# FFN down-projection column sums: dedicated scratch buffers and a new schedule on the vector engine

A Trainium2 kernel in raw Bass, reviewed for correctness before it was run.

## The reference

~~~python
import numpy as np
import jax
import jax.numpy as jnp
def _softmax(x, axis=-1):
    return jax.nn.softmax(x, axis=axis)
def _gelu(x):
    return jax.nn.gelu(x, approximate=True)
def _silu(x):
    return jax.nn.silu(x)
def _sigmoid(x):
    return jax.nn.sigmoid(x)
def _layernorm(x, axis=-1, eps=1e-05):
    m = jnp.mean(x, axis=axis, keepdims=True)
    v = jnp.var(x, axis=axis, keepdims=True)
    return (x - m) / jnp.sqrt(v + eps)
def _scatter_add(tgt, idx, src, axis=0):
    return tgt.at[idx].add(src)
def _segment_sum(src, seg, n):
    return jax.ops.segment_sum(src, seg, n)
kernel_name = 'mk_decoder_postln_d1_seqx_r8_411870'
def setup_inputs(seed: int=0):
    np.random.seed(seed)
    _w = jnp.asarray
    def _rec_inputs():
        import jax
        import jax.numpy as jnp
        _rk = jax.random.key(seed)
        x = 7.22e-05 + 1 * jax.random.normal(jax.random.fold_in(_rk, 1), (16, 128, 256), jnp.float32)
        _lenS = 128 - jax.random.randint(jax.random.fold_in(_rk, 7), (16,), 0, max(1, 128 // 4) + 1, jnp.int32)
        _lenS2 = 128 - jax.random.randint(jax.random.fold_in(_rk, 8), (16,), 0, max(1, 128 // 4) + 1, jnp.int32)
        _ctx_1024P = jax.random.normal(jax.random.fold_in(_rk, 11), (16, 16, 128), jnp.float32)
        _ctx_1024c = jax.random.dirichlet(jax.random.fold_in(_rk, 511), 0.3 * jnp.ones((16,), jnp.float32), (16, 128))
        _ctx_1024t = jnp.einsum('bsk,bkd->bsd', _ctx_1024c, _ctx_1024P)
        _ctx_1024t = _ctx_1024t * jax.lax.rsqrt(jnp.mean(jnp.square(_ctx_1024t)) + 1e-12) * 0.953939
        ctx_1024 = -1.39393e-06 + 0.999914 * (_ctx_1024t + 0.3 * jax.random.normal(jax.random.fold_in(_rk, 611), (16, 128, 128), jnp.float32))
        fside_BxSx2_0 = jax.random.uniform(jax.random.fold_in(_rk, 12), (16, 128, 2), jnp.float32, 0.0, 0.999707)
        return (x, ctx_1024, fside_BxSx2_0)
    x, ctx_1024, fside_BxSx2_0 = _rec_inputs()
    def _L0_attn_setup():
        import jax, jax.numpy as jnp
        import numpy as np
        EPS = 1e-05
        def _rmsnorm(x, eps=EPS):
            return x * jax.lax.rsqrt(jnp.mean(x * x, axis=-1, keepdims=True) + eps)
        def _bitlinear(x, w):
            xn = _rmsnorm(x)
            s = 127.0 / jnp.clip(jnp.max(jnp.abs(xn), axis=-1, keepdims=True), 1e-05, None)
            xq = jnp.clip(jnp.round(xn * s), -128.0, 127.0) / s
            xq = xn + jax.lax.stop_gradient(xq - xn)
            ws = 1.0 / jnp.clip(jnp.mean(jnp.abs(w)), 1e-05, None)
            wq = jnp.clip(jnp.round(w * ws), -1.0, 1.0) / ws
            wq = w + jax.lax.stop_gradient(wq - w)
            return jnp.einsum('bld,od->blo', xq, wq)
        def _hgrn_scan(i, f):
            def combine(a, b):
                fa, ia = a
                fb, ib = b
                return (fa * fb, ia * fb + ib)
            _, h = jax.lax.associative_scan(combine, (f, i), axis=2)
            return h
        def _forward(hidden_states, Wi, Wf, Wg, Wo, g_norm_weight, num_heads=1):
            b, l, d = hidden_states.shape
            i = _bitlinear(hidden_states, Wi)
            f = jax.nn.sigmoid(_bitlinear(hidden_states, Wf))
            i = jax.nn.silu(i) * (1.0 - f)
            i = i.reshape(b, l, num_heads, -1).transpose(0, 2, 1, 3)
            f = f.reshape(b, l, num_heads, -1).transpose(0, 2, 1, 3)
            h = _hgrn_scan(i, f)
            h = h.transpose(0, 2, 1, 3).reshape(b, l, d)
            g = _bitlinear(hidden_states, Wg)
            o = _rmsnorm(g) * g_norm_weight * (h * jax.nn.sigmoid(h))
            return _bitlinear(o, Wo)
        key = jax.random.key(seed)
        ks = jax.random.split(key, 5)
        B, L, D = (4, 256, 256)
        gain = 2 ** (-2.5) * (6.0 / (2 * D)) ** 0.5
        def w(k):
            return jax.random.uniform(k, (D, D), jnp.float32, -gain, gain)
        return {'hidden_states': jax.random.normal(ks[0], (B, L, D), jnp.float32), 'Wi': w(ks[1]), 'Wf': w(ks[2]), 'Wg': w(ks[3]), 'Wo': w(ks[4]), 'g_norm_weight': jnp.ones((D,), jnp.float32)}
    _L0_attn_all = _L0_attn_setup()
    _L0_attn_in = {k: v for k, v in _L0_attn_all.items() if k in ('Wi', 'Wf', 'Wg', 'Wo', 'g_norm_weight')}
    del _L0_attn_all
    def _L0_xattn_setup():
        import jax, jax.numpy as jnp
        import numpy as np
        DIM = 256
        CTX_DIM = 128
        N_HEADS = 32
        HEAD_DIM = DIM // N_HEADS
        POS_DIM = 2
        B, N, CTXN = (2, 256, 256)
        ROPE_BASE = 10000.0
        def apply_axial_rope(x, pos):
            b, n, h, d = x.shape
            p = pos.shape[-1]
            dpa = d // p
            half = dpa // 2
            freqs = ROPE_BASE ** (-jnp.arange(half, dtype=x.dtype) / half)
            ang = pos[..., :, None] * freqs
            cos = jnp.cos(ang)[:, :, None, :, :]
            sin = jnp.sin(ang)[:, :, None, :, :]
            xr = x.reshape(b, n, h, p, half, 2)
            x1, x2 = (xr[..., 0], xr[..., 1])
            out = jnp.stack([x1 * cos - x2 * sin, x1 * sin + x2 * cos], axis=-1)
            return out.reshape(b, n, h, d)
        key = jax.random.key(seed)
        ks = jax.random.split(key, 8)
        x = jax.random.normal(ks[0], (B, N, DIM), jnp.float32)
        ctx = jax.random.normal(ks[1], (B, CTXN, CTX_DIM), jnp.float32)
        pos_map = jax.random.uniform(ks[2], (B, N, POS_DIM), jnp.float32)
        ctx_pos_map = jax.random.uniform(ks[3], (B, CTXN, POS_DIM), jnp.float32)
        Wq = jax.random.normal(ks[4], (DIM, DIM), jnp.float32) / np.sqrt(DIM)
        Wkv = jax.random.normal(ks[5], (CTX_DIM, 2 * DIM), jnp.float32) / np.sqrt(CTX_DIM)
        Wout = jax.random.normal(ks[6], (DIM, DIM), jnp.float32) / np.sqrt(DIM)
        bout = jnp.zeros((DIM,), jnp.float32)
        return {'x': x, 'ctx': ctx, 'pos_map': pos_map, 'ctx_pos_map': ctx_pos_map, 'Wq': Wq, 'Wkv': Wkv, 'Wout': Wout, 'bout': bout}
    _L0_xattn_all = _L0_xattn_setup()
    _L0_xattn_in = {k: v for k, v in _L0_xattn_all.items() if k in ('Wq', 'Wkv', 'Wout', 'bout')}
    del _L0_xattn_all
    def _L0_ffn_setup():
        import jax, jax.numpy as jnp
        import numpy as np
        EPS = 1e-05
        def _quant_weight(w):
            scale = jnp.mean(jnp.abs(w)) + EPS
            wq = jnp.clip(jnp.round(w / scale), -1.0, 1.0)
            return (wq, scale)
        def _quant_act(x):
            s = jnp.max(jnp.abs(x), axis=-1, keepdims=True) / 127.0 + EPS
            xq = jnp.clip(jnp.round(x / s), -128.0, 127.0)
            return (xq, s)
        def _qlinear(x, w):
            wq, ws = _quant_weight(w)
            xq, xs = _quant_act(x)
            y = jnp.einsum('bsi,oi->bso', xq, wq)
            return y * xs * ws
        key = jax.random.key(seed)
        k1, k2, k3, k4 = jax.random.split(key, 4)
        H, I = (256, 1024)
        x = jax.random.normal(k1, (4, 512, H), dtype=jnp.float32)
        w_gate = jax.random.normal(k2, (I, H), dtype=jnp.float32) * (1.0 / np.sqrt(H))
        w_up = jax.random.normal(k3, (I, H), dtype=jnp.float32) * (1.0 / np.sqrt(H))
        w_down = jax.random.normal(k4, (H, I), dtype=jnp.float32) * (1.0 / np.sqrt(I))
        return {'x': x, 'w_gate': w_gate, 'w_up': w_up, 'w_down': w_down}
    _L0_ffn_all = _L0_ffn_setup()
    _L0_ffn_in = {k: v for k, v in _L0_ffn_all.items() if k in ('w_gate', 'w_up', 'w_down')}
    del _L0_ffn_all
    return {'x': x, 'ctx_1024': ctx_1024, 'fside_BxSx2_0': fside_BxSx2_0, 'L0_attn_Wi': _L0_attn_in['Wi'], 'L0_attn_Wf': _L0_attn_in['Wf'], 'L0_attn_Wg': _L0_attn_in['Wg'], 'L0_attn_Wo': _L0_attn_in['Wo'], 'L0_attn_g_norm_weight': _L0_attn_in['g_norm_weight'], 'L0_xattn_Wq': _L0_xattn_in['Wq'], 'L0_xattn_Wkv': _L0_xattn_in['Wkv'], 'L0_xattn_Wout': _L0_xattn_in['Wout'], 'L0_xattn_bout': _L0_xattn_in['bout'], 'L0_ffn_w_gate': _L0_ffn_in['w_gate'], 'L0_ffn_w_up': _L0_ffn_in['w_up'], 'L0_ffn_w_down': _L0_ffn_in['w_down']}
def reference(x, ctx_1024, fside_BxSx2_0, L0_attn_Wi, L0_attn_Wf, L0_attn_Wg, L0_attn_Wo, L0_attn_g_norm_weight, L0_xattn_Wq, L0_xattn_Wkv, L0_xattn_Wout, L0_xattn_bout, L0_ffn_w_gate, L0_ffn_w_up, L0_ffn_w_down):
    import jax
    import jax.numpy as jnp
    def _L0_attn_ref(hidden_states, Wi, Wf, Wg, Wo, g_norm_weight):
        import jax, jax.numpy as jnp
        import numpy as np
        EPS = 1e-05
        def _rmsnorm(x, eps=EPS):
            return x * jax.lax.rsqrt(jnp.mean(x * x, axis=-1, keepdims=True) + eps)
        def _bitlinear(x, w):
            xn = _rmsnorm(x)
            s = 127.0 / jnp.clip(jnp.max(jnp.abs(xn), axis=-1, keepdims=True), 1e-05, None)
            xq = jnp.clip(jnp.round(xn * s), -128.0, 127.0) / s
            xq = xn + jax.lax.stop_gradient(xq - xn)
            ws = 1.0 / jnp.clip(jnp.mean(jnp.abs(w)), 1e-05, None)
            wq = jnp.clip(jnp.round(w * ws), -1.0, 1.0) / ws
            wq = w + jax.lax.stop_gradient(wq - w)
            return jnp.einsum('bld,od->blo', xq, wq)
        def _hgrn_scan(i, f):
            def combine(a, b):
                fa, ia = a
                fb, ib = b
                return (fa * fb, ia * fb + ib)
            _, h = jax.lax.associative_scan(combine, (f, i), axis=2)
            return h
        def _forward(hidden_states, Wi, Wf, Wg, Wo, g_norm_weight, num_heads=1):
            b, l, d = hidden_states.shape
            i = _bitlinear(hidden_states, Wi)
            f = jax.nn.sigmoid(_bitlinear(hidden_states, Wf))
            i = jax.nn.silu(i) * (1.0 - f)
            i = i.reshape(b, l, num_heads, -1).transpose(0, 2, 1, 3)
            f = f.reshape(b, l, num_heads, -1).transpose(0, 2, 1, 3)
            h = _hgrn_scan(i, f)
            h = h.transpose(0, 2, 1, 3).reshape(b, l, d)
            g = _bitlinear(hidden_states, Wg)
            o = _rmsnorm(g) * g_norm_weight * (h * jax.nn.sigmoid(h))
            return _bitlinear(o, Wo)
        return _forward(hidden_states, Wi, Wf, Wg, Wo, g_norm_weight)
    def _L0_xattn_ref(x, ctx, pos_map, ctx_pos_map, Wq, Wkv, Wout, bout):
        import jax, jax.numpy as jnp
        import numpy as np
        DIM = 256
        CTX_DIM = 128
        N_HEADS = 32
        HEAD_DIM = DIM // N_HEADS
        POS_DIM = 2
        B, N, CTXN = (2, 256, 256)
        ROPE_BASE = 10000.0
        def apply_axial_rope(x, pos):
            b, n, h, d = x.shape
            p = pos.shape[-1]
            dpa = d // p
            half = dpa // 2
            freqs = ROPE_BASE ** (-jnp.arange(half, dtype=x.dtype) / half)
            ang = pos[..., :, None] * freqs
            cos = jnp.cos(ang)[:, :, None, :, :]
            sin = jnp.sin(ang)[:, :, None, :, :]
            xr = x.reshape(b, n, h, p, half, 2)
            x1, x2 = (xr[..., 0], xr[..., 1])
            out = jnp.stack([x1 * cos - x2 * sin, x1 * sin + x2 * cos], axis=-1)
            return out.reshape(b, n, h, d)
        b, n, _ = x.shape
        ctx_n = ctx.shape[1]
        q = (x @ Wq).reshape(b, n, N_HEADS, HEAD_DIM)
        k, v = jnp.split(ctx @ Wkv, 2, axis=-1)
        k = k.reshape(b, ctx_n, N_HEADS, HEAD_DIM)
        v = v.reshape(b, ctx_n, N_HEADS, HEAD_DIM)
        q = apply_axial_rope(q, pos_map)
        k = apply_axial_rope(k, ctx_pos_map)
        scale = 1.0 / np.sqrt(HEAD_DIM).astype(np.float32)
        logits = jnp.einsum('bqhd,bkhd->bhqk', q, k) * scale
        w = jax.nn.softmax(logits, axis=-1)
        attn = jnp.einsum('bhqk,bkhd->bqhd', w, v)
        attn = attn.reshape(b, n, N_HEADS * HEAD_DIM)
        return attn @ Wout + bout
    def _L0_ffn_ref(x, w_gate, w_up, w_down):
        import jax, jax.numpy as jnp
        import numpy as np
        EPS = 1e-05
        def _quant_weight(w):
            scale = jnp.mean(jnp.abs(w)) + EPS
            wq = jnp.clip(jnp.round(w / scale), -1.0, 1.0)
            return (wq, scale)
        def _quant_act(x):
            s = jnp.max(jnp.abs(x), axis=-1, keepdims=True) / 127.0 + EPS
            xq = jnp.clip(jnp.round(x / s), -128.0, 127.0)
            return (xq, s)
        def _qlinear(x, w):
            wq, ws = _quant_weight(w)
            xq, xs = _quant_act(x)
            y = jnp.einsum('bsi,oi->bso', xq, wq)
            return y * xs * ws
        gate = jax.nn.silu(_qlinear(x, w_gate))
        up = _qlinear(x, w_up)
        return _qlinear(gate * up, w_down)
    x = _layernorm(x + _L0_attn_ref(x, L0_attn_Wi, L0_attn_Wf, L0_attn_Wg, L0_attn_Wo, L0_attn_g_norm_weight), axis=-1)
    x = _layernorm(x + _L0_xattn_ref(x, ctx_1024, fside_BxSx2_0, fside_BxSx2_0, L0_xattn_Wq, L0_xattn_Wkv, L0_xattn_Wout, L0_xattn_bout), axis=-1)
    x = _layernorm(x + _L0_ffn_ref(x, L0_ffn_w_gate, L0_ffn_w_up, L0_ffn_w_down), axis=-1)
    return x
_drawn_inputs = setup_inputs
def setup_inputs(seed=0):
    import zlib
    import numpy as np
    out = dict(_drawn_inputs(seed))
    spreads = {'L0_attn_g_norm_weight': (1.0, 0.6), 'L0_xattn_bout': (0.0, 0.1)}
    factors = {'L0_attn_Wf': 5.576}
    for name, (base, spread) in spreads.items():
        noise = np.random.default_rng([zlib.crc32(name.encode()), seed]).standard_normal(out[name].shape)
        drawn = base * np.exp(spread * noise) if base else spread * noise
        out[name] = jnp.asarray(drawn.astype(out[name].dtype))
    for name, factor in factors.items():
        out[name] = (out[name] * factor).astype(out[name].dtype)
    return out
~~~

## The kernel before

This version passed the check below.

Parts that the change does not touch are left out, as marked.

~~~python
from contextlib import ExitStack
import concourse.bass as bass
from concourse import mybir
ALU = mybir.AluOpType
ACT = mybir.ActivationFunctionType
AX = mybir.AxisListType
F32 = mybir.dt.float32
F16 = mybir.dt.float16
P = 128
EPS = 1e-5
QMAX = 127.0
ROUND = 1536.0
def wait(eng, sem, value):
    if isinstance(value, int) and value <= 0:
        return
    eng.wait_ge(sem, value)
class Pipeline:
    def __init__(self, n, stages, unroll, first):
        self.n, self.stages, self.unroll, self.first = n, stages, unroll, first
    def at(self, step, s, only=None, **more):
        step(s % self.unroll, *[s - k if 0 <= s - k < self.n and (only is None or k in only) else None
                                for k in range(self.stages)], **more)
# ... lines 23 to 26 left out
def mixer_layer(nc, ctx, res, x, weights, gnw, B, S, D):
    G = 2
    NG = B // G
    DC = D // P
    GP = G * DC
    X, QS, region_w, region_g, ident, ident16, ones, K, psum, psum16, WqS, boutS, wmean = res
    ROOT = D ** -0.5
    I_, F_, G_, O_ = range(4)
    def sb(name, shape, dt=F32):
        return ctx.enter_context(nc.sbuf_tensor(name, shape, dt))
    def sem(name):
        return ctx.enter_context(nc.semaphore(name))
    n_w = 4 * DC * D
    W = region_w[:, 0:n_w].rearrange("p (n c d) -> p n c d", n=4, c=DC)
    Wlow = region_w[:, n_w:n_w + n_w // 2].bitcast(F16).rearrange("p (n c d) -> p n c d", n=4, c=DC)
    Wter = sb("Wter", [P, 4, DC, D], F16)
    WT = sb("WT", [P, DC, 4, D], F16)
    gn = sb("gn", [P, DC])
# ... lines 45 to 47 left out
    nthr = sb("nthr", [P, 4])
    junk = sb("junk", [P, 3, G, D], F16)
    xabs = sb("xabs", [P, B]); xsq = sb("xsq", [P, B]); xvar = sb("xvar", [P, B]); xr = sb("xr", [P, B])
    xclip = sb("xclip", [P, B]); xinv = sb("xinv", [P, B]); xq = sb("xq", [P, B])
    di = sb("di", [P, B]); df = sb("df", [P, B]); dgt = sb("dgt", [P, B]); dgt2 = sb("dgt2", [P, B])
    U = sb("U", [P, G, D], F16); XT = sb("XT", [P, G, DC, P], F16)
    TF = sb("TF", [P, G, D]); SI = sb("SI", [P, G, D]); NI = sb("NI", [P, G, D])
    FT = sb("FT", [P, GP, P]); H2 = sb("H2", [P, GP, P]); SH = sb("SH", [P, GP, P])
    GG = region_g[:].rearrange("p (b d) -> p b d", b=B)
# ... lines 57 to 60 left out
    UO = sb("UO", [P, G, D], F16); OT = sb("OT", [P, G, DC, P], F16)
    Y = X; X1 = X
# ... lines 63 to 418 left out
HALF_PI = 1.5707963267948966
PI_BELOW = 3.1415925
TWO_PI = 6.283185307179586
TWO_PI_HI = 6.28125
ROUND32 = 12582912.0
QK_TOP = 8192.0
SHIFT_ROW = 32768.0
ROPE_BASE = 10000.0
def attention_tables(nc, ctx, res, ctx_in, pos, Wq, Wkv, Wout, bout, B, S, D, HD):
    WqS, WkvS, WoutS, boutS, qcos, qsin, kcos, ksin, exp_scale, region_t = res
    PD = pos.shape[2]
    NF = HD // PD // 2
    A = B * PD * NF
    CD = ctx_in.shape[2]
    def sb(name, shape, dt=F32):
        return ctx.enter_context(nc.sbuf_tensor(name, shape, dt))
    def sem(name):
        return ctx.enter_context(nc.semaphore(name))
# ... lines 437 to 520 left out
def attention_layer(nc, ctx, res, ctx_in, B, S, D, H, HD):
    X1, QS, region_k, region_g, region_t, ident, ident16, K, psum, psum16, WkvS, WoutS, qcos, qsin, kcos, ksin, exp_scale = res
    DC = D // P
    R = P // 4
    NT = H // 4
    NCH = 4
    HC = H // NCH
    NA = HD // 2
    NB = 4
    def sb(name, shape, dt=F32):
        return ctx.enter_context(nc.sbuf_tensor(name, shape, dt))
    def sem(name):
        return ctx.enter_context(nc.semaphore(name))
    CS = [sb(f"CS{i}", [P, P]) for i in range(2)]
    CT = sb("CT", [P, P])
    KS = sb("KS", [P, D])
    V = [region_g[:, i * H * R:(i + 1) * H * R].rearrange("p (h r) -> p h r", r=R) for i in range(NB)]
    rqA = sb("rqA", [P, D]); rqB = sb("rqB", [P, D]); rkA = sb("rkA", [P, D]); rkB = sb("rkB", [P, D])
    RQ = sb("RQ", [P, D]); RK = sb("RK", [P, D])
    QA = [sb(f"QA{i}", [P, H, R], F16) for i in range(2)]; KA = [sb(f"KA{i}", [P, H, R], F16) for i in range(2)]
    nq = NT * P // 2
    QT = [region_t[:, i * nq:(i + 1) * nq].bitcast(F16).rearrange("p (n q) -> p n q", q=P) for i in range(NB)]
    KT = [sb(f"kt{i}", [P, NT, P], F16) for i in range(NB)]
    M = sb("M", [P, 4, NT]); MN = sb("MN", [P, 4, NT], F16); MT = sb("MT", [H, P], F16)
    PB = [sb(f"PB{i}", [P, 2, HC // 2, P]) for i in range(2)]
    PO = sb("PO", [P, NCH, P]); rs = sb("rs", [P, H]); AT = sb("AT", [P, H, HD]); ATT = sb("ATT", [P, DC, P])
    Y = X1; X2 = X1
    ysum = sb("y2sum", [P, B]); nmean = sb("n2mean", [P, B]); yvar = sb("y2var", [P, B])
    rstd = sb("r2std", [P, B]); nmean_r = sb("n2mean_r", [P, B]); t1 = sb("t12", [P, 1]); junk = sb("junk2", [P, D], F16)
    filled = sem("filled"); V_filled = sem("V_filled"); X2_done = sem("X2_done")
    c_in = [sem(f"c_in{i}") for i in range(2)]
# ... lines 552 to 555 left out
    L_done = sem("L_done"); max_done = sem("max_done"); mn_done = sem("mn_done"); mT_done = sem("mT_done")
    MT_done = sem("MT_done"); shift_in = sem("shift_in"); LT_done = sem("LT_done"); exp_done = sem("exp_done")
    pv_done = sem("pv_done"); PO_done = sem("PO_done"); poT_done = sem("poT_done"); rs_done = sem("rs_done")
    AT_done = sem("AT_done"); aT_done = sem("aT_done"); ATT_done = sem("ATT_done"); y_done = sem("y2_done")
    Y_done = sem("Y2_done"); mean_done = sem("mean2_done"); var_done = sem("var2_done"); t1_done = sem("t12_done")
# ... lines 561 to 577 left out
    def sync(sp):
        def step(ph, *ts):
# ... lines 580 to 595 left out
            def keys(lag):
# ... lines 597 to 599 left out
                i, n = (ph - lag) % 2, (ph - lag) % NB
                wait(sp, LT_done, NCH * (t - 3))
                sp.wait_ge(k2_done, t + 1)
                sp.dma_start_transpose(KT[n][:], KA[i][:].rearrange("p h r -> p (h r)")).then_inc(KT_in[i], 16)
            def queries(lag):
# ... lines 605 to 607 left out
                i, n = (ph - lag) % 2, (ph - lag) % NB
                wait(sp, LT_done, NCH * (t - 3))
                sp.wait_ge(q2_done, t + 1)
                sp.dma_start_transpose(QT[n][:], QA[i][:].rearrange("p h r -> p (h r)")).then_inc(QT_in[i], 16)
# ... lines 612 to 687 left out
    def scalar(act):
        def step(ph, *ts):
# ... lines 690 to 703 left out
            def values(lag):
# ... lines 705 to 708 left out
                act.wait_ge(kv_done, t + 1)
                wait(act, pv_done, NCH * (t - 3))
                act.activation(pairs[:, :, 0:4:3, 0:HD], ps_kv[:, D:2 * D].rearrange("p (g e d) -> p g e d", e=2, d=HD),
                               ACT.Copy).then_inc(V_done, 1)
            def exp(lag, c):
                t = ts[lag]
                if t is None:
                    return
                act.wait_ge(LT_done, NCH * t + c + 1)
                wait(act, pv_done, NCH * t + c - 1)
                act.activation(PB[c % 2][:], ps_P, ACT.Exp, scale=exp_scale[:, 0:1]).then_inc(exp_done, 1)
            def sums(lag):
                t = ts[lag]
                if t is None:
                    return
                act.wait_ge(pv_done, NCH * t + NCH)
                wait(act, poT_done, t)
                act.activation(PO[:], ps_v, ACT.Copy).then_inc(PO_done, 1)
# ... lines 727 to 752 left out
    def vector(dve):
        dve.wait_ge(filled, 4)
        def step(ph, *ts):
# ... lines 756 to 775 left out
            def rowmax(lag, c):
                t = ts[lag]
                if t is None:
                    return
                dve.wait_ge(L_done, NCH * t + c + 1)
                if c == 0:
                    wait(dve, mn_done, t)
                n, j = slots(c)
                dve.tensor_reduce(M[:, j:j + 2, n:n + 4], ps_L, AX.X, ALU.max).then_inc(max_done, 1)
            def negate(lag):
                t = ts[lag]
                if t is None:
                    return
                dve.wait_ge(max_done, NCH * t + NCH)
                wait(dve, mT_done, t)
                dve.tensor_scalar(MN[:], M[:], -1.0 / SHIFT_ROW, None, ALU.mult).then_inc(mn_done, 1)
# ... lines 792 to 840 left out
    def tensor(pe):
        def step(ph, *ts, before_sums=None):
# ... lines 843 to 856 left out
            def logits(lag, c):
# ... lines 858 to 861 left out
                if c == 0:
                    pe.wait_ge(QT_in[i % 2], landed(t, i % 2))
                    pe.wait_ge(KT_in[i % 2], landed(t, i % 2))
                wait(pe, max_done, NCH * t + c)
                n, j = slots(c)
                for k in range(4):
# ... lines 868 to 879 left out
            def logitsT(lag, c):
# ... lines 881 to 884 left out
                if c == 0:
                    pe.wait_ge(shift_in, 64 * t + 64)
                wait(pe, exp_done, NCH * t + c)
                n, j = slots(c)
                for k in range(4):
# ... lines 890 to 894 left out
            def values(lag, c):
# ... lines 896 to 898 left out
                if c == 0:
                    pe.wait_ge(V_done, t + 1)
                    wait(pe, PO_done, t)
                pe.wait_ge(exp_done, NCH * t + c + 1)
                for e in range(2):
                    for g in range(4):
                        h = HC * c + 2 * g + e
                        ins = pe.matmul(ps_v[R * g:R * g + R, c], V[(ph - lag) % NB][:, h],
                                        PB[c % 2][:, g // 2, 2 * (g % 2) + e],
                                        start=(e == 0), stop=(e == 1), tile_position=(0, R * g))
                ins.then_inc(pv_done, 1)
            def sums(lag):
                t = ts[lag]
# ... lines 912 to 914 left out
                wait(pe, Y_done, t)
                for n in range(NCH):
                    ins = pe.transpose(ps_po[:, n * P:(n + 1) * P], PO[:, n], ident[:])
                ins.then_inc(poT_done, 1)
# ... lines 919 to 960 left out
    return dict(sync=sync, gpsimd=gpsimd, scalar=scalar, vector=vector, tensor=tensor, fill_values=fill_values,
                steps=Pipeline(B, 7, NB, 2), NCH=NCH, V_filled=V_filled, X2_done=X2_done, rq_done=rq_done, MT_done=MT_done, max_done=max_done,
                exp_done=exp_done, pv_done=pv_done, V_done=V_done, PO_done=PO_done)
def ffn_weights(nc, ctx, res, w_gate, w_up, w_down, D, I):
    FW, region_k, region_w, ident16, ones, wmean, psum, psum16 = res
    DC, IC = D // P, I // P
    n_w = 3
    size = IC * D
    NT = 2 * n_w
    def sb(name, shape, dt=F32):
        return ctx.enter_context(nc.sbuf_tensor(name, shape, dt))
    def sem(name):
        return ctx.enter_context(nc.semaphore(name))
    raw = region_k[:, 0:n_w * size].rearrange("p (n k) -> p n k", n=n_w)
    low = region_k[:, n_w * size:n_w * size + size // 2].bitcast(F16)
    ter = region_w[:, 0:n_w * size // 2].bitcast(F16).rearrange("p (n k) -> p n k", n=n_w)
    wabs = sb("fwabs", [P, n_w]); thr = sb("fthr", [P, n_w]); nthr = sb("fnthr", [P, n_w])
    w_in = [sem(f"fw_in{n}") for n in range(n_w)]
# ... lines 979 to 987 left out
    def magnitudes(act, n):
        act.wait_ge(w_in[n], 16)
        wait(act, abs_done, n)
        act.activation(low, raw[:, n], ACT.Abs, accum_out=wabs[:, n:n + 1]).then_inc(abs_done, 1)
    def total(pe):
        pe.wait_ge(abs_done, n_w)
        pe.matmul(ps_tot, ones[:], wabs[:], start=True, stop=True).then_inc(tot_done, 1)
        pe.wait_ge(mean_done, 1)
    def thresholds(dve):
        dve.wait_ge(tot_done, 1)
        dve.tensor_scalar(wmean[:, 4:4 + n_w], ps_tot, 1.0 / (D * I), EPS, ALU.mult, ALU.add).then_inc(mean_done, 1)
        dve.wait_ge(mean_done, 1)
        dve.tensor_scalar(thr[:], wmean[:, 4:4 + n_w], 0.5, None, ALU.mult)
        dve.tensor_scalar(nthr[:], wmean[:, 4:4 + n_w], -0.5, None, ALU.mult).then_inc(thr_done, 1)
        dve.wait_ge(thr_done, 1)
    def ternary(dve, n):
        wait(dve, ter_done, n)
        dve.tensor_scalar(low, raw[:, n], nthr[:, n:n + 1], None, ALU.is_lt).then_inc(low_done, 1)
        dve.wait_ge(low_done, n + 1)
        dve.scalar_tensor_tensor(out=ter[:, n], in0=raw[:, n], scalar=thr[:, n:n + 1], in1=low,
                                 op0=ALU.is_gt, op1=ALU.subtract).then_inc(ter_done, 1)
    def transposes(pe, n):
        pe.wait_ge(ter_done, n + 1)
        wait(pe, WT_done, n)
        wait(pe, WT2_done, n)
        for b in range(2):
            for k in range(IC):
                if n < 2:
                    at, source = k * P, k * D + b * P
                else:
                    c, o = k // DC, k % DC
                    at, source = c * D + o * P, o * I + (4 * b + c) * P
                ins = pe.transpose(ps_t[b][:, at:at + P], ter[:, n, source:source + P], ident16[:])
            ins.then_inc(T_done, 1)
    def first_bank(dve, n):
        dve.wait_ge(T_done, 2 * n + 1)
        dve.tensor_copy(FW[:, 2 * n], ps_t[0]).then_inc(WT_done, 1)
    def second_bank(act, n):
        act.wait_ge(T_done, 2 * n + 2)
        act.activation(FW[:, 2 * n + 1], ps_t[1], ACT.Copy).then_inc(WT2_done, 1)
    return dict(loads=loads, magnitudes=magnitudes, total=total, thresholds=thresholds, ternary=ternary,
                transposes=transposes, first_bank=first_bank, second_bank=second_bank, n_w=n_w,
                ter_done=ter_done, WT_done=WT_done, WT2_done=WT2_done)
def ffn_layer(nc, ctx, res, out, B, S, D, I):
    X2, region_q, region_g, FW, ident16, K, wmean, psum, psum16 = res
    DC, IC = D // P, I // P
    GATE, UP, DOWN = 4, 5, 6
    gateT = [FW[:, c] for c in range(DC)]
    upT = [FW[:, DC + c] for c in range(DC)]
    downT = FW[:, 4:6].rearrange("p b (c d) -> p (b c) d", d=D)
    def sb(name, shape, dt=F32):
        return ctx.enter_context(nc.sbuf_tensor(name, shape, dt))
    def sem(name):
        return ctx.enter_context(nc.semaphore(name))
    xabs = sb("fxabs", [P, B]); xs = sb("xs", [P, B]); xinv = sb("fxinv", [P, B])
    gs = sb("gs", [P, B])
    us = sb("us", [P, B]); usq = sb("usq", [P, B])
    UR = sb("FUR", [P, D], F16); U = [sb(f"FU{i}", [P, D], F16) for i in range(2)]
    XT = [sb(f"FXT{i}", [P, DC, P], F16) for i in range(2)]
    SG = region_q[:, 0:I]
    HH = region_q[:, I:3 * I].rearrange("p (b i) -> p b i", b=2)
    UH = region_q[:, 3 * I:4 * I].bitcast(F16).rearrange("p (b i) -> p b i", b=2)
    HT = region_g[:, I:2 * I].bitcast(F16).rearrange("p (b c q) -> p b c q", b=2, q=P)
    dsum = sb("dsum", [P, D], F16); nround = sb("nround", [P, P], F16)
    dhalf = region_g[:, 2 * I:2 * I + I // 2].bitcast(F16); dquarter = region_g[:, 2 * I + I // 2:2 * I + 3 * I // 4].bitcast(F16)
    habs = sb("habs", [P, B])
    t0 = sb("ft0", [P, 4]); hq = sb("hq", [P, B]); hs = sb("hs", [P, B])
    Y = X2; OUT = X2
    ysum = sb("fysum", [P, B]); nmean = sb("fnmean", [P, B]); yvar = sb("fyvar", [P, B])
    rstd = sb("frstd", [P, B]); nmean_r = sb("fnmean_r", [P, B]); t1 = sb("ft1", [P, 1]); nmr = sb("fnmr", [P, B])
    junk = region_g[:, 0:D // 2].bitcast(F16)
    scales_done = sem("fscales_done"); dsum_done = sem("dsum_done")
    ur_done = sem("fur_done"); u_done = sem("fu_done"); XT_in = [sem(f"fXT_in{i}") for i in range(2)]
    gate_done, up_done, sg_done, hh_done = (sem(f"{name}_done") for name in ("gate", "up", "sg", "hh"))
    habs_done = sem("habs_done"); chain = sem("fchain"); hscale_done = sem("hscale_done"); uh_done = sem("uh_done")
    HT_in = [sem(f"HT_in{i}") for i in range(2)]; y_done = sem("fy_done"); Y_done = sem("fY_done")
    mean_done = sem("fmean3_done"); var_done = sem("fvar_done"); t1_done = sem("ft1_done"); rs_done = sem("frs_done")
    rstd_done = sem("frstd_done"); out_done = sem("out_done"); stored = sem("stored")
    ps_gate = psum[:, 0:2, :]
    ps_up = psum[:, 2:4, :]
    ps_y = psum[:, 6, 0:D]
    def col(t):
        return slice(t, t + 1) if isinstance(t, int) else bass.ds(t, 1)
    def landed(t, i):
        return 16 * (t // 2 + 1) if isinstance(t, int) else (t + 2 - i) * 8
    def flat(ap):
        return ap.rearrange("p b i -> p (b i)")
    def sync(sp):
        def step(ph, *ts):
            def inputs(lag):
                t = ts[lag]
                if t is None:
                    return
                i = (ph - lag) % 2
                sp.wait_ge(u_done, t + 1)
                wait(sp, up_done, t - 1)
                sp.dma_start_transpose(XT[i][:], U[i][:]).then_inc(XT_in[i], 16)
            def hidden(lag):
                t = ts[lag]
                if t is None:
                    return
                i = (ph - lag) % 2
                sp.wait_ge(uh_done, t + 1)
                wait(sp, y_done, t - 1)
                sp.dma_start_transpose(HT[:, i], UH[:, i]).then_inc(HT_in[i], 16)
            def store(lag):
                t = ts[lag]
                if t is None:
                    return
                sp.wait_ge(out_done, t + 1)
                sp.dma_start(out[t], OUT[:, t, :]).then_inc(stored, 16)
            inputs(0)
            hidden(3)
            store(7)
        return step
    def all_stored(sp):
        sp.wait_ge(stored, 16 * B)
    def gpsimd(pool):
        def step(ph, *ts):
            def hidden_scale(lag):
                t = ts[lag]
                if t is None:
                    return
                n = 3 * t
                pool.wait_ge(habs_done, t + 1)
                nc.gpsimd.tensor_tensor(t0[:, 0:1], habs[:, col(t)], usq[:, col(t)], ALU.mult).then_inc(chain, 1)
                pool.wait_ge(chain, n + 1)
                nc.gpsimd.tensor_tensor(t0[:, 1:2], t0[:, 0:1], K.eps[:, 0:1], ALU.add).then_inc(chain, 1)
                pool.wait_ge(chain, n + 2)
# ... lines 1117 to 1199 left out
                dve.tensor_tensor(HH[:, i], SG, flat(ps_up), ALU.mult).then_inc(hh_done, 1)
            def largest(lag):
                t = ts[lag]
                if t is None:
                    return
                dve.wait_ge(hh_done, t + 1)
                dve.tensor_reduce(habs[:, col(t)], HH[:, (ph - lag) % 2], AX.X, ALU.max,
                                  apply_absolute_value=True).then_inc(habs_done, 1)
            def residual(lag):
                t = ts[lag]
                if t is None:
                    return
                dve.wait_ge(y_done, t + 1)
                dve.scalar_tensor_tensor(out=Y[:, t, :], in0=ps_y, scalar=hs[:, col(t)], in1=X2[:, t, :],
                                         op0=ALU.mult, op1=ALU.add, accum_out=ysum[:, col(t)]).then_inc(Y_done, 1)
            inputs(0)
            hidden(2)
            largest(2)
            residual(5)
        return step
    def tensor(pe):
        def step(ph, *ts):
            def gates(lag):
                t = ts[lag]
                if t is None:
                    return
                i = (ph - lag) % 2
                pe.wait_ge(XT_in[i], landed(t, i))
                wait(pe, sg_done, t)
                for n in range(2):
                    for c in range(DC):
                        ins = pe.matmul(ps_gate[:, n], XT[i][:, c], gateT[c][:, half(n)], start=(c == 0), stop=(c == DC - 1))
                ins.then_inc(gate_done, 1)
            def ups(lag):
                t = ts[lag]
                if t is None:
                    return
                i = (ph - lag) % 2
                wait(pe, hh_done, t)
                for n in range(2):
                    for c in range(DC):
                        ins = pe.matmul(ps_up[:, n], XT[i][:, c], upT[c][:, half(n)], start=(c == 0), stop=(c == DC - 1))
                ins.then_inc(up_done, 1)
            def output(lag):
                t = ts[lag]
                if t is None:
                    return
                i = (ph - lag) % 2
                wait(pe, Y_done, t)
                if not isinstance(t, int) or t == 0:
                    pe.wait_ge(dsum_done, 4)
                pe.matmul(ps_y, nround[:], dsum[:], start=True, stop=False)
                pe.wait_ge(HT_in[i], landed(t, i))
                for c in range(IC):
                    ins = pe.matmul(ps_y, HT[:, i, c], downT[:, c], start=False, stop=(c == IC - 1))
                ins.then_inc(y_done, 1)
            gates(0)
            ups(0)
            output(3)
        return step
    def half(n):
        return slice(n * I // 2, (n + 1) * I // 2)
    def column_sums(dve):
        dve.memset(nround[:], -ROUND).then_inc(dsum_done, 1)
        dve.tensor_tensor(dhalf, FW[:, 4], FW[:, 5], ALU.add).then_inc(dsum_done, 1)
        dve.wait_ge(dsum_done, 2)
        dve.tensor_tensor(dquarter, dhalf[:, 0:2 * D], dhalf[:, 2 * D:4 * D], ALU.add).then_inc(dsum_done, 1)
        dve.wait_ge(dsum_done, 3)
        dve.tensor_tensor(dsum[:], dquarter[:, 0:D], dquarter[:, D:2 * D], ALU.add).then_inc(dsum_done, 1)
    def scales(dve, group, lo, hi):
        t = slice(lo, hi)
        dve.tensor_reduce(xabs[:, t], X2[:, t, :], AX.X, ALU.max, apply_absolute_value=True).then_inc(scales_done, 1)
        dve.wait_ge(scales_done, 3 * group + 1)
        dve.tensor_scalar(xs[:, t], xabs[:, t], 1.0 / QMAX, EPS, ALU.mult, ALU.add).then_inc(scales_done, 1)
        dve.wait_ge(scales_done, 3 * group + 2)
        dve.reciprocal(xinv[:, t], xs[:, t])
        dve.tensor_scalar(gs[:, t], xs[:, t], wmean[:, GATE:GATE + 1], None, ALU.mult)
        dve.tensor_scalar(us[:, t], xs[:, t], wmean[:, UP:UP + 1], None, ALU.mult)
        dve.tensor_scalar(usq[:, t], xs[:, t], wmean[:, UP:UP + 1], 1.0 / QMAX, ALU.mult, ALU.mult).then_inc(scales_done, 1)
        dve.wait_ge(scales_done, 3 * group + 3)
    return dict(sync=sync, gpsimd=gpsimd, scalar=scalar, vector=vector, tensor=tensor, scales=scales, column_sums=column_sums,
                all_stored=all_stored, steps=Pipeline(B, 8, 2, 4))
class Constants:
    def __init__(self, sb, width):
        self.mhalf = sb("mhalf", [P, width])
        self.mone = sb("mone", [P, width])
        self.eps = sb("eps", [P, width])
        self.mean = sb("mean_factor", [P, width])
        self.mean_r = sb("mean_r_factor", [P, width])
        self.inv_qmax = sb("inv_qmax", [P, width])
def decoder_layer(nc, x, ctx_in, pos, Wi, Wf, Wg, Wo, gnw, Wq, Wkv, Wout, bout, w_gate, w_up, w_down, out):
    B, S, D = x.shape
    H = 32
    HD = D // H
    I = w_gate.shape[0]
    assert S == P and ctx_in.shape[2] == P
    with ExitStack() as ctx:
        def sb(name, shape, dt=F32):
            return ctx.enter_context(nc.sbuf_tensor(name, shape, dt))
        DC = D // P
        X = sb("X", [P, B, D])
        region_q = sb("region_q", [P, B * D])
        region_k = sb("region_k", [P, 3 * 2 * I + I])
        region_g = sb("region_g", [P, B * D])
        region_t = sb("region_t", [P, B * P])
        region_w = sb("region_w", [P, 3 * I])
        QS = region_q[:].rearrange("p (b d) -> p b d", b=B)
        ident = sb("ident", [P, P]); ident16 = sb("ident16", [P, P], F16); ones = sb("ones", [P, P])
        K = Constants(sb, B)
        wmean = sb("wmean", [P, 8])
        WqS = sb("WqS", [P, DC, D]); WkvS = sb("WkvS", [P, 2 * D]); WoutS = sb("WoutS", [P, DC, D])
        boutS = sb("boutS", [P, D])
        qcos = sb("qcos", [P, B * HD // 2]); qsin = sb("qsin", [P, B * HD]); kcos = sb("kcos", [P, B * HD // 2])
        ksin = sb("ksin", [P, B * HD]); exp_scale = sb("exp_scale", [P, 1])
        FW = sb("FW", [P, 6, I], F16)
        psum = ctx.enter_context(nc.psum_tensor("psum", [P, 8, 512], F32))
        psum16 = psum[:].bitcast(F16)
        tables = attention_tables(nc, ctx, (WqS, WkvS, WoutS, boutS, qcos, qsin, kcos, ksin, exp_scale, region_t),
                                  ctx_in, pos, Wq, Wkv, Wout, bout, B, S, D, HD)
        mixer = mixer_layer(nc, ctx, (X, QS, region_w, region_g, ident, ident16, ones, K, psum, psum16, WqS, boutS,
                                      wmean), x, (Wi, Wf, Wg, Wo), gnw, B, S, D)
        attn = attention_layer(nc, ctx, (X, QS, region_k, region_g, region_t, ident, ident16, K, psum, psum16, WkvS,
                                         WoutS, qcos, qsin, kcos, ksin, exp_scale), ctx_in, B, S, D, H, HD)
        ffw = ffn_weights(nc, ctx, (FW, region_k, region_w, ident16, ones, wmean, psum, psum16), w_gate, w_up, w_down,
                          D, I)
        ffn = ffn_layer(nc, ctx, (X, region_q, region_g, FW, ident16, K, wmean, psum, psum16), out, B, S, D, I)
        M_END = mixer["steps"].n
        A_END = B
        A_ALL = B + attn["steps"].stages - 1
        BESIDE = 3
        A_LOOP = attn["steps"].first * attn["steps"].unroll
        F_LOOP = ffn["steps"].first * ffn["steps"].unroll
        F_ALL = B + ffn["steps"].stages - 1
        LAST_EXP = A_ALL - 4
        NG, NCH = mixer["NG"], attn["NCH"]
        with nc.Block() as block:
            @block.sync
            def _(sp):
# ... lines 1338 to 1344 left out
                for s in range(A_ALL):
                    attn["steps"].at(step, s)
                feed = ffn["sync"](sp)
                for s in range(F_ALL):
                    ffn["steps"].at(feed, s)
                ffn["all_stored"](sp)
            @block.gpsimd
            def _(pool):
# ... lines 1353 to 1384 left out
                attn["steps"].loop(pool, att)
                feed = ffn["gpsimd"](pool)
                for s in range(A_END, A_ALL - 1):
                    attn["steps"].at(att, s)
                ffn["steps"].at(feed, 3)
                attn["steps"].at(att, A_ALL - 1)
                for s in range(4, F_LOOP):
                    ffn["steps"].at(feed, s)
                ffn["steps"].loop(pool, feed)
                for s in range(B, F_ALL):
                    ffn["steps"].at(feed, s)
            @block.scalar
            def _(act):
# ... lines 1398 to 1415 left out
                for k in range(BESIDE):
                    mixer["steps"].at(mix, M_END + 1 + k)
                    act.wait_ge(attn["V_filled"], 2 * k + 2)
                    ffw["second_bank"](act, k)
                    attn["steps"].at(att, k)
                mixer["steps"].at(mix, M_END + 1 + BESIDE)
                act.wait_ge(attn["V_filled"], 2 * BESIDE + 2)
                for s in range(BESIDE, A_LOOP):
                    attn["steps"].at(att, s)
                attn["steps"].loop(act, att)
                feed = ffn["scalar"](act)
                for s in range(A_END, LAST_EXP + 1):
                    attn["steps"].at(att, s)
                act.preload_act_table_set("silu_and_others")
                act.wait_ge(attn["rq_done"], B)
                for s in range(LAST_EXP + 1, A_ALL):
                    ffn["steps"].at(feed, s - (LAST_EXP + 1))
                    attn["steps"].at(att, s)
                for s in range(A_ALL - (LAST_EXP + 1), F_LOOP):
                    ffn["steps"].at(feed, s)
                ffn["steps"].loop(act, feed)
                for s in range(B, F_ALL):
                    ffn["steps"].at(feed, s)
            @block.vector
            def _(dve):
                tables["angles"](dve)
                mix = mixer["vector"](dve)
                for s in range(mixer["steps"].first):
                    mixer["steps"].at(mix, s)
                    if s == 1:
                        mixer["x_scales"](dve, 1)
                    if s == 2:
                        mixer["x_scales"](dve, 2)
                    if s == 3:
                        mixer["x_scales"](dve, 3)
                    if s == 0:
                        tables["largest"](dve)
                    if s == 3:
                        tables["factors"](dve)
                ffw["thresholds"](dve)
                mixer["steps"].loop(dve, mix)
                mixer["steps"].at(mix, M_END)
                ffw["ternary"](dve, 0)
                att = attn["vector"](dve)
                for k in range(BESIDE):
                    mixer["steps"].at(mix, M_END + 1 + k)
                    if k < 2:
                        ffw["ternary"](dve, k + 1)
                    ffw["first_bank"](dve, k)
                    attn["steps"].at(att, k)
                dve.wait_ge(mixer["x1_done"], NG)
                for s in range(BESIDE, A_LOOP):
                    attn["steps"].at(att, s)
                attn["steps"].loop(dve, att)
                feed = ffn["vector"](dve)
                for s in range(A_END, A_ALL):
                    attn["steps"].at(att, s)
                    if s == A_END:
                        dve.wait_ge(attn["X2_done"], 1 * B // 4)
                        ffn["scales"](dve, 0, 0 * B // 4, 1 * B // 4)
                        dve.wait_ge(attn["rq_done"], B)
                    if s == LAST_EXP:
                        dve.wait_ge(attn["X2_done"], 3 * B // 4)
                        ffn["scales"](dve, 1, 1 * B // 4, 3 * B // 4)
                        dve.wait_ge(attn["exp_done"], NCH * B)
                        dve.wait_ge(attn["pv_done"], NCH * B)
                        ffn["column_sums"](dve)
                    if s >= LAST_EXP - 1:
                        ffn["steps"].at(feed, s - (LAST_EXP - 1))
                dve.wait_ge(attn["X2_done"], 4 * B // 4)
                ffn["scales"](dve, 2, 3 * B // 4, 4 * B // 4)
                for s in range(A_ALL - (LAST_EXP - 1), F_LOOP):
                    ffn["steps"].at(feed, s)
                ffn["steps"].loop(dve, feed)
                for s in range(B, F_ALL):
                    ffn["steps"].at(feed, s)
            @block.tensor
            def _(pe):
                mix = mixer["tensor"](pe)
                for s in range(mixer["steps"].first):
                    mixer["steps"].at(mix, s)
                    if s == 3:
                        pe.wait_ge(tables["attn_in"], 4 * 16)
                pe.wait_ge(mixer["Y_done"], 2)
                ffw["total"](pe)
                mixer["steps"].loop(pe, mix)
                mixer["steps"].at(mix, M_END)
                att = attn["tensor"](pe)
                banks = mixer["banks_read"]
                pe.wait_ge(banks["i"], NG)
                pe.wait_ge(banks["g"], NG)
                for k in range(BESIDE):
                    mixer["steps"].at(mix, M_END + 1 + k)
                    ffw["transposes"](pe, k)
                    if k == 0:
                        pe.wait_ge(banks["ni"], NG)
                        pe.wait_ge(tables["v_in"], 8 * 16)
                    if k == 1:
                        pe.wait_ge(banks["f"], NG)
                        pe.wait_ge(banks["xT"], NG)
                        pe.wait_ge(banks["oT"], NG)
                    if k == 2:
                        pe.wait_ge(ffw["WT_done"], ffw["n_w"])
                        pe.wait_ge(ffw["WT2_done"], ffw["n_w"])
                    attn["steps"].at(att, k)
                mixer["steps"].at(mix, M_END + 1 + BESIDE)
                pe.wait_ge(banks["h"], NG)
                pe.wait_ge(banks["x1T"], NG)
                pe.wait_ge(banks["y"], NG)
                pe.wait_ge(banks["q"], NG)
                pe.wait_ge(tables["out_in"], 16 * 16)
                for s in range(BESIDE, A_LOOP):
                    attn["steps"].at(att, s)
                attn["steps"].loop(pe, att)
                feed = ffn["tensor"](pe)
                def first():
                    pe.wait_ge(attn["max_done"], NCH * B)
                    pe.wait_ge(attn["exp_done"], NCH * B)
                    ffn["steps"].at(feed, 0)
                for s in range(A_END, A_ALL):
                    attn["steps"].at(att, s, before_sums=first if s == LAST_EXP else None)
                pe.wait_ge(attn["PO_done"], B)
                for s in range(1, F_LOOP):
                    ffn["steps"].at(feed, s)
                ffn["steps"].loop(pe, feed)
                for s in range(B, F_ALL):
                    ffn["steps"].at(feed, s)
_INS = ['x', 'ctx_1024', 'fside_BxSx2_0', 'L0_attn_Wi', 'L0_attn_Wf', 'L0_attn_Wg', 'L0_attn_Wo',
        'L0_attn_g_norm_weight', 'L0_xattn_Wq', 'L0_xattn_Wkv', 'L0_xattn_Wout', 'L0_xattn_bout',
        'L0_ffn_w_gate', 'L0_ffn_w_up', 'L0_ffn_w_down']
def kernel(**inputs):
# ... lines 1547 to 1552 left out
    for name in _INS:
        a = _np.ascontiguousarray(inputs[name])
        arrays[f"in_{name}_dram"] = a
        args.append(nc.dram_tensor(f"in_{name}_dram", a.shape, _mybir.dt.from_np(a.dtype), kind="ExternalInput").ap())
    shape = inputs["x"].shape
    out = nc.dram_tensor("out_0_dram", shape, _mybir.dt.from_np(_np.dtype("float32")), kind="ExternalOutput").ap()
# ... lines 1559 to 1562 left out
~~~

## The change

The column sums of the ternary down weights cancel the rounding offset `ROUND` in the down projection. Their scratch, `dhalf` and `dquarter`, lay in `region_g`, which attention's `V` slots also use, so the vector engine had to wait for the last exponentials and value matmuls before computing them. The change gives both their own SBUF tensors, so the sums depend only on `FW`. It also takes the two waits and the sums out of the attention tail, at `s == LAST_EXP`, so that the FFN can start there sooner.

~~~diff
--- before.py
+++ after.py
@@ -1048,9 +1048,9 @@
     HH = region_q[:, I:3 * I].rearrange("p (b i) -> p b i", b=2)
     UH = region_q[:, 3 * I:4 * I].bitcast(F16).rearrange("p (b i) -> p b i", b=2)
     HT = region_g[:, I:2 * I].bitcast(F16).rearrange("p (b c q) -> p b c q", b=2, q=P)
     dsum = sb("dsum", [P, D], F16); nround = sb("nround", [P, P], F16)
-    dhalf = region_g[:, 2 * I:2 * I + I // 2].bitcast(F16); dquarter = region_g[:, 2 * I + I // 2:2 * I + 3 * I // 4].bitcast(F16)
+    dhalf = sb("dhalf", [P, I], F16); dquarter = sb("dquarter", [P, I // 2], F16)
     habs = sb("habs", [P, B])
     t0 = sb("ft0", [P, 4]); hq = sb("hq", [P, B]); hs = sb("hs", [P, B])
     Y = X2; OUT = X2
     ysum = sb("fysum", [P, B]); nmean = sb("fnmean", [P, B]); yvar = sb("fyvar", [P, B])
@@ -1260,11 +1260,11 @@
     def half(n):
         return slice(n * I // 2, (n + 1) * I // 2)
     def column_sums(dve):
         dve.memset(nround[:], -ROUND).then_inc(dsum_done, 1)
-        dve.tensor_tensor(dhalf, FW[:, 4], FW[:, 5], ALU.add).then_inc(dsum_done, 1)
+        dve.tensor_tensor(dhalf[:], FW[:, 4], FW[:, 5], ALU.add).then_inc(dsum_done, 1)
         dve.wait_ge(dsum_done, 2)
-        dve.tensor_tensor(dquarter, dhalf[:, 0:2 * D], dhalf[:, 2 * D:4 * D], ALU.add).then_inc(dsum_done, 1)
+        dve.tensor_tensor(dquarter[:], dhalf[:, 0:2 * D], dhalf[:, 2 * D:4 * D], ALU.add).then_inc(dsum_done, 1)
         dve.wait_ge(dsum_done, 3)
         dve.tensor_tensor(dsum[:], dquarter[:, 0:D], dquarter[:, D:2 * D], ALU.add).then_inc(dsum_done, 1)
     def scales(dve, group, lo, hi):
         t = slice(lo, hi)
@@ -1476,11 +1476,8 @@
                         dve.wait_ge(attn["rq_done"], B)
                     if s == LAST_EXP:
                         dve.wait_ge(attn["X2_done"], 3 * B // 4)
                         ffn["scales"](dve, 1, 1 * B // 4, 3 * B // 4)
-                        dve.wait_ge(attn["exp_done"], NCH * B)
-                        dve.wait_ge(attn["pv_done"], NCH * B)
-                        ffn["column_sums"](dve)
                     if s >= LAST_EXP - 1:
                         ffn["steps"].at(feed, s - (LAST_EXP - 1))
                 dve.wait_ge(attn["X2_done"], 4 * B // 4)
                 ffn["scales"](dve, 2, 3 * B // 4, 4 * B // 4)
~~~

## The check

The check is the build for the chip, then a run in the instruction-level simulator with its race detector on. The run must end, and the outputs must be finite and agree with the reference within bounds. The ways it can end:

A. it passes
B. a data race: two accesses to the same memory (SBUF, PSUM or DRAM) that nothing orders, a PSUM bank conflict among them
C. a semaphore race: a wait that different increments can meet, or an increment or clear that is not ordered with a wait and can change what the wait sees
D. deadlock or hang: instructions wait on each other for ever, whether the build finds the cycle, the simulator stops, or the run times out
E. NaN or inf turns up in an output or on the way
F. wrong values: finite, but they differ from the reference by more than the check allows
G. a read of memory that was never written or still holds another tile's data, or an access out of bounds
H. the build refuses the kernel: no space, an operand or instruction that the hardware rules do not allow, or a check of the builder such as low-precision accumulation
I. the chip stops the program with an error

## The review, before the run

**Numbers.** B=16, D=256, I=1024, DC=2 and IC=8. `A_ALL` = 16+7-1 = 22, `LAST_EXP` = 18 and `F_LOOP` = 8.

**Scratch shapes.** `dhalf` is `[P, 1024]` F16 and `dquarter` is `[P, 512]` F16. The old region slices bitcast to the same widths. `FW[:, 4]` and `FW[:, 5]` are 1024 wide. The slices `0:2*D` and `2*D:4*D` halve 1024, and `0:D` and `D:2*D` halve 512. The added `[:]` is right for tensor handles. All adds stay in F16 with small integers, so they remain exact.

**SBUF space.** The new tensors cost 2 KiB + 1 KiB per partition. The large visible allocations are X 16, region_q 16, region_k 28, region_g 16, region_t 8, region_w 12 and FW 12 KiB. Mixer tiles add about 30 to 35 KiB, attention about 38 KiB, and the rest about 15 KiB. That is roughly 195 to 200 KiB of the about 208 KiB usable on trn2 (the Trainium skill, "SBUF — State Buffer"). It is tight and some allocations are not shown, so a small risk remains.

**What the removed waits ordered.** `dve.wait_ge(attn["pv_done"], NCH * B)` protected `region_g` while `V` was still being read. The FFN's other early writer there is the `HT` transpose DMA, at `region_g[:, I:2 * I]`, which is V slot 1.
- It waits on `uh_done`, which follows from `hh_done` and from `up_done`.
- `up_done` comes from the tensor engine after its value matmuls in program order, because `first()` runs at `s == LAST_EXP`.
- Matmuls complete in order, so this path stays ordered without the vector wait.
- `HH` and `SG` lie in `region_q`, and `dve.wait_ge(attn["rq_done"], B)` is still there.
- PSUM banks 0–3 for gate and up are guarded by `max_done` and `exp_done` in `first()`.

**`dsum_done`, increments against waits.** This is the place that deserves the least trust.
- All four increments are inside `column_sums`: the memset of `nround`, the `dhalf` add, the `dquarter` add and the `dsum` add.
- The only call was `ffn["column_sums"](dve)` under `if s == LAST_EXP:`. The diff deletes it, and no hunk adds one.
- The hunk offsets (1048→1048, 1260→1260, 1476→1476) leave no room for an inserted line earlier in the file.
- The whole `@block.vector` body is shown, and no call remains in it. A second call hidden elsewhere would have run the body twice in the passing version, which is not plausible.
- `column_sums` is still defined and returned in the dict, so nothing fails at build time. After the change `dsum_done` stays at 0.

**The consumer.** In `output`, the tensor engine executes `if not isinstance(t, int) or t == 0: pe.wait_ge(dsum_done, 4)` before `pe.matmul(ps_y, nround[:], dsum[:], ...)`. The call `output(3)` has t=0 at FFN step 3, which lies in `for s in range(1, F_LOOP)`. The wait needs 4 and can never see more than 0.

**Tracing the stall.**
- The tensor engine finishes `gates` and `ups` for t=0..3 and then stops in `output` with t=0, so `y_done` stays at 0.
- The vector engine reaches FFN step 5. `hidden(2)` and `largest(2)` for t=3 can run, because `up_done` reaches 4. Then `residual(5)` with t=0 blocks on `dve.wait_ge(y_done, t + 1)`.
- Sync blocks in `hidden` at t=2 on `wait(sp, y_done, t - 1)`. If it got past that, `all_stored` would still need 256 on `stored`.
- No other engine increments `dsum_done`, so nothing releases the chain.

**Uninitialised reads.** `dsum` and `nround` are never written now. The wait sits in front of the only matmul that reads them, so neither NaN nor an unwritten read can appear before the stall. No output row is stored, so no value comparison is reached.

**Semaphore races.** `scales_done` still counts three per group over groups 0, 1 and 2 in order. It is unaffected.

Chances: A 2%, B 2%, C 1%, D 89%, E 1%, F 1%, G 1%, H 3%, I 0%.

Forecast: D

## The result

The version deadlocked.

~~~text
DeadlockException: Deadlock detected!
simulate(): machine quiescent with 37 timeline(s) still parked — deadlock:
  core 0 I-1262: parked on SemWait { wait: SyncWait { sync_type: semaphore, id: 238, ant_name: Some("fY_done"), wait_mode: sem_ge_imm, wait_value: Some(1), wait_reg: None }, receive_overhead_ns: 35 }
  core 0 I-1263: parked on DeviceAcquire { device: Engine { engine: Pool, component: WAIT_STAGE }, role: OTHER, parts: DeviceParts { mask: 65535, mode: 0 } }
  core 0 I-1265: parked on DeviceAcquire { device: Engine { engine: Pool, component: WAIT_STAGE }, role: OTHER, parts: DeviceParts { mask: 65535, mode: 0 } }
  core 0 I-1267: parked on DeviceAcquire { device: Engine { engine: Pool, component: WAIT_STAGE }, role: OTHER, parts: DeviceParts { mask: 65535, mode: 0 } }
  core 0 I-1269: parked on DeviceAcquire { device: Engine { engine: Pool, component: WAIT_STAGE }, role: OTHER, parts: DeviceParts { mask: 65535, mode: 0 } }
  core 0 I-1270: parked on DeviceAcquire { device: Engine { engine: Pool, component: WAIT_STAGE }, role: OTHER, parts: DeviceParts { mask: 65535, mode: 0 } }
  core 0 I-1272: parked on DeviceAcquire { device: Engine { engine: Pool, component: WAIT_STAGE }, role: OTHER, parts: DeviceParts { mask: 65535, mode: 0 } }
  core 0 I-1274: parked on DeviceAcquire { device: Engine { engine: Pool, component: WAIT_STAGE }, role: OTHER, parts: DeviceParts { mask: 65535, mode: 0 } }
  core 0 I-1275: parked on DeviceAcquire { device: Engine { engine: Pool, component: WAIT_STAGE }, role: OTHER, parts: DeviceParts { mask: 65535, mode: 0 } }
  core 0 I-2308: parked on SemWait { wait: SyncWait { sync_type: semaphore, id: 227, ant_name: Some("gate_done"), wait_mode: sem_ge_imm, wait_value: Some(5), wait_reg: None }, receive_overhead_ns: 4 }
  core 0 I-313: parked on SemWait { wait: SyncWait { sync_type: semaphore, id: 237, ant_name: Some("fy_done"), wait_mode: sem_ge_imm, wait_value: Some(1), wait_reg: None }, receive_overhead_ns: 0 }
  core 0 I-3638: parked on SemWait { wait: SyncWait { sync_type: semaphore, id: 237, ant_name: Some("fy_done"), wait_mode: sem_ge_imm, wait_value: Some(1), wait_reg: None }, receive_overhead_ns: 7 }
  core 0 I-3640: parked on DeviceAcquire { device: Engine { engine: DVE, component: WAIT_STAGE }, role: OTHER, parts: DeviceParts { mask: 65535, mode: 0 } }
  core 0 I-3642: parked on DeviceAcq
~~~

## The repair

A later version passed the same check. Against the failing version:

~~~diff
--- before.py
+++ after.py
@@ -1457,18 +1457,20 @@
                 mixer["steps"].at(mix, M_END)
                 ffw["ternary"](dve, 0)
                 att = attn["vector"](dve)
                 for k in range(BESIDE):
                     mixer["steps"].at(mix, M_END + 1 + k)
                     if k < 2:
                         ffw["ternary"](dve, k + 1)
                     ffw["first_bank"](dve, k)
                     attn["steps"].at(att, k)
+                dve.wait_ge(ffw["WT2_done"], ffw["n_w"])
+                ffn["column_sums"](dve)
                 dve.wait_ge(mixer["x1_done"], NG)
                 for s in range(BESIDE, A_LOOP):
                     attn["steps"].at(att, s)
                 attn["steps"].loop(dve, att)
                 feed = ffn["vector"](dve)
                 for s in range(A_END, A_ALL):
                     attn["steps"].at(att, s)
                     if s == A_END:
                         dve.wait_ge(attn["X2_done"], 1 * B // 4)
~~~

## Why

**The fault.** The diff deletes the only call of `ffn["column_sums"](dve)`, under `if s == LAST_EXP:` in the vector block, together with its two waits. It puts no call anywhere else. All four increments of `dsum_done` are inside `column_sums`: the memset of `nround`, the add into `dhalf`, the add into `dquarter` and the add into `dsum`. The count therefore stays at 0. The consumer was left as it was: in `output`, under `if not isinstance(t, int) or t == 0:`, the tensor engine still runs `pe.wait_ge(dsum_done, 4)`.

**Waiter and holder.** This is not a cycle, because the holder is gone from the program. The tensor engine reaches `output(3)` with t=0 at FFN step 3. Before it, in code order, lie `gates(0)` and `ups(0)` for t=0 to 3; behind it lie `gates(0)` for t=4 and the `y_done` increment of `output`. The rest follows:

- `gate_done` stops at 4. I-2308 waits for 5, the value for t=4, whose producer stands behind the blocked wait.
- `y_done` stays at 0. The vector engine reaches `residual(5)` with t=0 at step 5 and waits for 1. This fits I-3638 on `fy_done`, with I-3640 after it parked on the DVE wait stage.
- Sync's `hidden(3)` with t=2 runs `wait(sp, y_done, t - 1)`, again a wait for 1. I-313 shows that semaphore and value.
- `Y_done` is incremented by `residual`, so it too stays at 0. I-1262 waits for `fY_done` at 1, with Pool instructions queued behind it.

**The repair.** `ffn["column_sums"](dve)`, placed after the `BESIDE` loop, supplies the four increments. That satisfies the wait and also writes `nround` and `dsum`. It cures the fault and does not silence a check: the wait is unchanged and the later version's outputs passed.

The added `dve.wait_ge(ffw["WT2_done"], ffw["n_w"])` orders the sums after the other engine's last write of their inputs. `FW[:, 5]` is written by the scalar engine in `second_bank` for n=2, whose increment brings `WT2_done` to 3. `FW[:, 4]` comes from the vector engine's own `first_bank`, earlier in its queue. By the Trainium skill, "VectorE: DVE Perf Modes", queue order alone does not make such a read safe on a chip; here the vector engine's own wait on `max_done` in `negate`, in attention step 2, stands between the copy and the add, and it needs the increment of a `rowmax` issued after the copy. The wait alone would not cure the deadlock.

**Unrelated lines.** Moving `dhalf` and `dquarter` out of `region_g`, and the `[:]` added to their uses, did not cause the stall, and the repair keeps both. The separate buffers suit the early call, because attention's `V` slots are in `region_g`. The deleted waits on `exp_done` and `pv_done` also stay deleted.

**Not settled.** The tool text breaks off inside its fourteenth of 37 entries, and no entry for `dsum_done` is printed. The semaphore entries name no engine, so I-313 and I-2308 are matched by semaphore and value. Restoring the call at its old place with the new buffers was not run.

## On a chip

A chip would hang as well, since no instruction in the program raises `dsum_done` and the tensor engine would wait for 4 for ever. The Trainium skill, "Debugging Trainium Hangs", lists unsatisfiable semaphore waits among the causes of kernel hangs. No run on a chip is shown.

## The review in hindsight

The forecast was right and so was the cause. The deciding step was to list every increment of `dsum_done`, find all four inside `column_sums`, and then look for a remaining call. The review checked that the hunk offsets leave no room for one earlier in the file and that the whole `@block.vector` body has none. Setting that 0 against `pe.wait_ge(dsum_done, 4)` settled the letter.

It also separated the deadlock from the unwritten reads. `nround` and `dsum` are never written, but the wait stands before the first matmul that reads them, so the stall comes first.

Its trace agrees with the printed entries: gates stopped after t=3 (`gate_done` waited for at 5), and both the residual and the sync wait on `fy_done` at 1. The trace did not follow GpSimd, whose parked instructions follow a wait for `fY_done` in the tool's list, or name the wait on `gate_done`, probably the scalar engine's, whose FFN code is not printed. Both are consequences of the same missing increments.

## What to carry to other kernels

When a change moves a step from one place in an engine's schedule to another, confirm that the call exists at the new place and not only that it left the old one. For each semaphore the moved function increments, count the increments still issued and compare them with every wait on every engine. A helper that is still defined and returned builds without complaint, and the simulator may then list mostly secondary waits, so trace back from them to the semaphore that has no producer. At the new place, check which waits its inputs and the buffers it writes need there, and add them, as the repair does for `FW[:, 5]` with `WT2_done`.
